# A change to a kernel

A Trainium2 kernel in raw Bass. Each change is traced through the code before it is run; then its result is given, and at the end why.

## The inputs

From the reference program:

~~~python
kernel_name = 'mk_recurrent_d2_jaxref_r8_8caf19'
~~~

The reference program's inputs, by name, type and shape:

~~~text
L0_attn_x: float32 [16, 256, 128]
L0_attn_W_w: float32 [384, 128]
L0_attn_W_b: float32 [384]
L0_attn_proj_w: float32 [128, 128]
L0_attn_proj_b: float32 [128]
L0_attn_ln_g: float32 [128]
L0_attn_ln_b: float32 [128]
L0_attn_rpb: float32 [511, 16]
L0_ffn_gate_W: float32 [128, 8]
L0_ffn_gate_b: float32 [8]
L0_ffn_W1: float32 [8, 128, 512]
L0_ffn_b1: float32 [8, 512]
L0_ffn_W2: float32 [8, 512, 128]
L0_ffn_b2: float32 [8, 128]
L1_attn_W_Q: float32 [128, 128]
L1_attn_W_K: float32 [128, 128]
L1_attn_W_V: float32 [128, 128]
L1_ffn_Wr: float32 [128, 8]
L1_ffn_rb: float32 [8]
L1_ffn_W1: float32 [8, 128, 256]
L1_ffn_W2: float32 [8, 256, 128]
L1_ffn_W3: float32 [8, 128, 256]
L1_ffn_Ws1: float32 [128, 256]
L1_ffn_Ws2: float32 [256, 128]
L1_ffn_Ws3: float32 [128, 256]
~~~

## The kernel

This version passes the check below. Parts that the changes do not touch are left out, as marked.

~~~python
from contextlib import ExitStack
import numpy as np
import concourse.bass as bass
from concourse import mybir
F32 = mybir.dt.float32
BF16 = mybir.dt.bfloat16
I32 = mybir.dt.int32
ALU = mybir.AluOpType
ACT = mybir.ActivationFunctionType
X = mybir.AxisListType.X
P = 128
B, S = 16, 256
# ... lines 13 to 15 left out
H, HD = 16, 8
# ... lines 17 to 19 left out
SLOTS = 256
# ... lines 21 to 37 left out
PARTS = 3
KROWS = PARTS * PARTS * HD
QUAD = 4
# ... lines 41 to 44 left out
CLOSE_FROM = 3
# ... lines 46 to 49 left out
SCALE0 = float(1.0 / np.sqrt(np.float32(P)))
SCALE1 = 1.0 / float(np.sqrt(P))
# ... lines 52 to 66 left out
def in_order(fulls, first, every):
    out, half = [], 0
    for i in range(fulls + HALVES):
        if i >= first and (i - first) % every == 0 and half < HALVES:
            out.append((fulls + half, fulls * SLOTS + half * P, 1))
            half += 1
        else:
            out.append((i - half, SLOTS * (i - half), 2))
# ... lines 75 to 78 left out
def rows_of(order, i):
    at, n = order[i][1:]
    return slice(at, at + n * P)
# ... lines 82 to 87 left out
def wait_if(eng, sem, value):
    if not isinstance(value, int) or value > 0:
        eng.wait_ge(sem, value)
def middle(R, D, f, sem, before_it, m):
# ... lines 92 to 95 left out
    shift_by, before, owner = m.shift_by, m.before, m.owner
# ... lines 97 to 119 left out
    def tables(sp):
        sp.dma_start(f.w_sh[:], D["W"][1][E, :, :]).then_inc(s["tables_in"], 16)
        sp.dma_start(f.cos_sin, D["cos_sin"]).then_inc(s["tables_in"], 16)
        sp.dma_start(f.decay, D["decay"].rearrange("(t p) k -> p t k", p=P)).then_inc(s["tables_in"], 16)
    def turn(pe, g):
        wait_if(pe, s["xt_ok"], g - 1)
        pe.wait_ge(s["xn_ok"], GT * (g + 1))
        for k in range(GT):
            mm = pe.transpose(p_x[g % 2][:, k * P:(k + 1) * P], R.xn[:, GT * g + k, 0:P], R.ident[:])
        mm.then_inc(s["turned"], 1)
    def router(pe, g):
        pe.wait_ge(s["xt_ok"], g + 1)
        for t in range(GT * g, GT * (g + 1)):
            mm = pe.matmul(p_g[:, E * t:E * (t + 1)], R.xt[:, P * t:P * (t + 1)], R.gate_w[1][:],
# ... lines 134 to 140 left out
    def up(pe, i):
# ... lines 142 to 146 left out
        for c in range(4):
            mm = pe.matmul(ph[u][c // 2][:, c % 2 * SLOTS:(c % 2 + 1) * SLOTS], f.w_sh[:, c * P:(c + 1) * P],
                           R.xt[:, SLOTS * i:SLOTS * (i + 1)], start=True, stop=True)
        mm.then_inc(s["up_ok"], 1)
    def down(pe, i):
# ... lines 152 to 154 left out
        for k in range(2):
            for c in range(2):
                at = c * SLOTS + k * P
                mm = pe.matmul(p_y[u][:, k * P:(k + 1) * P], hid[u][:, at:at + P],
# ... lines 159 to 177 left out
    def normalise(act, g):
        act.wait_ge(s["shift_ok"], g + 1)
        for t in range(GT * g, GT * (g + 1)):
            act.activation(R.xn[:, t, 0:P], R.x[:, t, :], ACT.Identity, bias=shift[:, t:t + 1],
                           scale=R.rstd[:, t:t + 1]).then_inc(s["xn_ok"], 1)
    def copy_xt(act, g):
        act.wait_ge(s["turned"], g + 1)
        act.activation(R.xt[:, GT * P * g:GT * P * (g + 1)], p_x[g % 2][:], ACT.Copy).then_inc(s["xt_ok"], 1)
    def keep_logits(act):
        act.wait_ge(s["sel_ok"], 1)
        act.activation(R.logits[:].rearrange("p t e -> p (t e)"), p_g[:, 0:E * NT], ACT.Copy, scale=SCALE1
                       ).then_inc(s["logits_ok"], 1)
    def read_up(act, i):
# ... lines 191 to 194 left out
        act.activation(lin[u][:], ph[u][0][:], ACT.Copy).then_inc(s["read_ok"], 1)
    def read_y(act, i):
        act.wait_ge(s["down_ok"], i + 1)
        act.activation(f.shared[:, 2 * i:2 * i + 2, :], p_y[i % 2][:, 0:2 * P].rearrange("p (k d) -> p k d", k=2),
                       ACT.Copy).then_inc(s["y_ok"], 1)
    def scalar(act):
# ... lines 201 to 211 left out
        for i in own:
# ... lines 213 to 215 left out
            if i == 1:
                for n in range(2):
                    act.wait_ge(s["diff_ok"], n + 1)
                    act.activation(R.weight[n][:], top_logit[n], ACT.Exp).then_inc(s["exps"], 1)
    def multiply(pool, g):
        r = g % loaded
        pool.wait_ge(s["gate_ok"], g + 1)
        pool.tensor_tensor(y[r][:], y[r][:], R.s[:, group(g), :], ALU.mult).then_inc(s["pool_prod"], 1)
# ... lines 224 to 230 left out
    def gpsimd(pool):
# ... lines 232 to 235 left out
        for i in own:
# ... lines 237 to 239 left out
            pool.tensor_tensor(hid[u][:], lin[u][:], pre[u][:], ALU.mult).then_inc(s["hid_ok"], 1)
    def vector(dve):
# ... lines 242 to 246 left out
        def multiply_here(g):
            dve.wait_ge(s["gate_ok"], g + 1)
            dve.tensor_tensor(y[g % loaded][:], y[g % loaded][:], R.s[:, group(g), :], ALU.mult
# ... lines 250 to 263 left out
        def shift_x(g):
            dve.wait_ge(s["rstd_ok"], g + 1)
            dve.scalar_tensor_tensor(out=shift[:, group(g)], in0=R.mean_var[:, group(g), 0], scalar=-1.0,
                                     in1=R.rstd[:, group(g)], op0=ALU.mult, op1=ALU.mult
# ... lines 268 to 280 left out
        def one_hot(out, logits):
            step(dve.tensor_reduce(best[:], logits, X, ALU.max))
            step(dve.tensor_tensor(hit[:], logits, best[:].unsqueeze(2).to_broadcast(per_tile), ALU.is_equal))
            step(dve.tensor_tensor(hit[:], hit[:], em8, ALU.mult))
# ... lines 285 to 289 left out
        dve.scalar_tensor_tensor(out=sel[:], in0=p_g[:, 0:E * NT].rearrange("p (t e) -> p t e", e=E), scalar=SCALE1,
                                 in1=R.rb[:].unsqueeze(1).to_broadcast(per_tile), op0=ALU.mult, op1=ALU.add
# ... lines 292 to 294 left out
        step(dve.scalar_tensor_tensor(out=sel[:], in0=R.pick[0][:], scalar=-BIG, in1=sel[:],
                                      op0=ALU.mult, op1=ALU.add))
# ... lines 297 to 300 left out
        for n in range(2):
            step(dve.tensor_tensor(hit[:], R.logits[:], R.pick[n][:], ALU.mult))
# ... lines 303 to 313 left out
        step(dve.tensor_scalar(rows[:, 0:E], tiles[:], float(SLOTS), None, ALU.mult))
        step(dve.tensor_tensor(tiles[:], total[:], rows[:, 0:E], ALU.is_gt))
        step(dve.tensor_scalar(rows[:, E:2 * E], tiles[:], float(P), None, ALU.mult))
# ... lines 317 to 328 left out
        step(dve.tensor_tensor(beyond, beyond, shift_by[:].unsqueeze(2).to_broadcast([P, E, NT]), ALU.mult))
# ... lines 330 to 334 left out
        dve.tensor_tensor(R.xn[:, :, P + 1:P + 2], R.weight[0][:].unsqueeze(2), best[:].unsqueeze(2), ALU.mult
                          ).then_inc(s["weight_ok"], 1)
        dve.tensor_tensor(R.weight[1][:], R.weight[1][:], best[:], ALU.mult).then_inc(s["weight_ok"], 1)
        for n in range(2):
            step(dve.tensor_tensor(hit[:], slot[:].rearrange("p e t -> p t e"), R.pick[n][:], ALU.mult))
# ... lines 340 to 345 left out
        step(dve.tensor_scalar(owner[1], owner[0], float(E), float(E), ALU.is_ge, ALU.mult))
# ... lines 347 to 350 left out
def scatter(pool, R, D, tiles):
    for t in tiles:
        pool.indirect_dma_start(D["slots0"], bass.IndirectOffsetOnAxis(ap=R.pos[0][:, t:t + 1], axis=0),
                                R.xn[:, t, :], None).then_inc(R.scattered, 16)
def first_half(nc, R, D, f):
# ... lines 356 to 361 left out
    with ExitStack() as ctx:
        sem, sem_m = Sems(nc, ctx), Sems(nc, ctx)
        def sb(name, shape, dt=F32):
            return ctx.enter_context(nc.sbuf_tensor(tag + name, shape, dt))
        def ps(name):
            return ctx.enter_context(nc.psum_tensor(tag + name, [P, 512], F32))
        stacks, parts = sb("stacks", [P, 4, H * S // 2]), [sb(f"part{u}", [P, PARTS * S]) for u in range(2)]
        part = [parts[u][:].bitcast(BF16).rearrange("p (n c) -> p n c", n=PARTS) for u in range(2)]
# ... lines 370 to 373 left out
        high = [f.cos_sin_as_high] + [sb(f"high{r}", [P, QUAD, S]) for r in range(1, args)]
        top = [sb(f"top{r}", [P, 2, QUAD]) for r in range(args)]
        prob_more = sb("prob_more", [P, 2 * QUAD - 2, S + P])
        prob = [f.w_sh_as_prob + [prob_more[:, x, :] for x in range(QUAD - 2)],
# ... lines 378 to 388 left out
        e_x_t = [high[(last - 3) % args][:, u, :] for u in range(2)]
# ... lines 390 to 401 left out
        before = counted[:, 0:ROUTED0 * 2 * E].rearrange("p (i e) -> p i e", e=2 * E)
        owner = [sb(f"owner{n}", [P, ROUTED0]) for n in range(2)]
        p_qk, p_misc, p_o = ps("p_qk"), ps("p_misc"), ps("p_o")
        p_s = [ps(f"p_s{r}") for r in range(banks)]
# ... lines 406 to 411 left out
        m.lin, m.pre = ([high[n][:, 2 * u:2 * u + 2, :].rearrange("p a s -> p (a s)") for u in range(2)] for n in (1, 2))
        m.hid = [over_va[0][:, 2 * S * u:2 * S * (u + 1)] for u in range(2)]
        m.sel = over_va[1][:, 0:E * NT].rearrange("p (t e) -> p t e", e=E)
        m.before = parts[1][:, 0:ROUTED1 * 2 * E].rearrange("p (i e) -> p i e", e=2 * E)
# ... lines 416 to 427 left out
        at_h = 2 * P * AHEAD[1]
        m.hid1, m.pre1 = ([e_ws[:, at_h + 2 * SLOTS * (2 * n + u):at_h + 2 * SLOTS * (2 * n + u + 1)]
                           .rearrange("p (c s) -> p c s", s=SLOTS) for u in range(2)] for n in range(2))
# ... lines 431 to 437 stand in the diff
        m.top = [one.rearrange("p (n t d) -> p n t d", n=2, t=GT) for one in
                 (high[1][:].rearrange("p a s -> p (a s)"), high[2][:].rearrange("p a s -> p (a s)"), over_va[0], over_va[1])]
        m.neg_max, m.total1, m.rden = sb("neg_max", [P, 2]), sb("total1", [P, 2]), [sb(f"h_rden{u}", [P, 2]) for u in range(2)]
        spare = 2 * E * NT + ROUTED1 * 2
        m.top_logit = [over_va[1][:, spare + NT * u:spare + NT * (u + 1)] for u in range(2)]
        m.bank = [p_o, p_s[0], p_s[1], p_s[2], p_t[0], p_misc, p_qk, p_t[1]]
        m.p_x, m.p_g, m.p_r, m.ph = [p_misc, p_qk], p_t[1], p_o, [[p_s[0], p_s[1]], [p_s[2], p_t[0]]]
        e_pt, e_ph, e_py = p_qk, [[p_s[0], p_s[1]], [p_s[2], p_t[0]]], [p_t[1], p_o]
        s = {n: sem(tag + n) for n in (
# ... lines 447 to 450 left out
            "zeros_ok", "ones_ok", "qk_mm", "part1", "part2", "part3", "rest_ok", "v_mm", "v_ok", "scored", "max_ok",
            "low_ok", "exp_ok", "turned", "prob_ok", "weighed", "o_raw_ok", "o_turned", "rden_ok", "on_ok", "on_turned",
            "o_t_ok", "projected", "y_ok", "stats_ok", "mv_ok", "eps_ok", "rstd_ok", "yg_ok", "s_ok")}
# ... lines 454 to 466 left out
        def spill(sp, b):
# ... lines 468 to 471 left out
            for k, first, n in ((1, 0, PARTS), (0, 0, PARTS), (0, PARTS, PARTS - 1)):
                dst = bass.AP(tensor=D["parts"].tensor, offset=at_parts(b, k) + first * P * S,
                              ap=[[S, P], [P * S, n], [1, S]])
                sp.dma_start(dst, part[u][:, 0:n, k * S:(k + 1) * S]).then_inc(spilled[u], 16)
        def stack(sp, b, f):
            u = b % 2
            wait_if(sp, s["scored"], H * (b - 2) + HALF * (f + 1))
            sp.wait_ge(spilled[u], 48 * (b // 2 + 1))
            heads = slice(HALF * f, HALF * (f + 1))
            for k, to, shift in ((1, kst, 0), (0, qst, P * S)):
                src = bass.AP(tensor=D["parts"].tensor, offset=at_parts(b, k) + HALF * f * S,
                              ap=[[H * S, PARTS * HD], [shift, PARTS], [1, HALF * S]])
                sp.dma_start(to[u][:, heads, :], src).then_inc(stacked[u][f], 16)
# ... lines 485 to 489 left out
        def e_load_w(sp, i):
            r = i % e_ahead
            at = ORDER0[i][0]
            e = sp.value_load(R.tile_expert[0:1, at:at + 1], min_val=0, max_val=E - 1)
# ... lines 494 to 507 left out
        def _(sp):
# ... lines 509 to 523 left out
            for b in range(B):
# ... lines 525 to 527 left out
                if b == 2:
                    sp.dma_start(R.w_x1[:], D["w_x1"]).then_inc(s["w_x1_in"], 16)
# ... lines 530 to 545 left out
            sp.wait_ge(s["s_ok"], NT)
# ... lines 547 to 550 left out
        def turn_x(pe, g):
            wait_if(pe, s["xt_ok"], g - 1)
            for k in range(GT):
                t = GT * g + k
                pe.wait_ge(s["xn_ok"], t + 1)
                mm = pe.transpose(p_s[g % 2][:, k * P:(k + 1) * P], R.xn[:, t, 0:P], R.ident[:])
            mm.then_inc(s["x_turned"], 1)
        def gate(pe, g):
# ... lines 559 to 561 left out
            for t in range(GT * g, GT * (g + 1)):
                mm = pe.matmul(p_misc[:, E * t:E * (t + 1)], R.xt[:, P * t:P * (t + 1)], R.gate_w[0][:],
# ... lines 564 to 573 left out
        def project(pe, b):
# ... lines 575 to 578 left out
            if b >= 3:
                pe.wait_ge(s["v_ok"], 2 * (b - 1))
            pe.matmul(p_qk[:, 0:S], R.w_qkv[:, 0:P], R.xt[:, S * b:S * (b + 1)], start=True, stop=True)
            pe.matmul(p_qk[:, S:2 * S], R.w_qkv[:, P:2 * P], R.xt[:, S * b:S * (b + 1)], start=True, stop=True
                      ).then_inc(s["qk_mm"], 1)
        def values_in(b):
            return p_qk if b else p_o
        def values(pe, b):
            if b:
                pe.wait_ge(s["part3"], min(b + 2, B))
            for k in range(2):
                at = S * b + k * P
                mm = pe.matmul(values_in(b)[:, k * P:(k + 1) * P], R.xt[:, at:at + P], R.w_qkv[:, 2 * P:3 * P],
                               start=True, stop=True)
            mm.then_inc(s["v_mm"], 1)
        def score(pe, m, x):
# ... lines 595 to 598 left out
            wait_if(pe, s["max_ok"], 2 * (n - banks + 1))
            q, k = qst[b % 2][:, h, :], kst[b % 2][:, h, :]
            pe.matmul(p_s[n % banks][:, 0:S], q[:, P:S], k, start=True, stop=True)
            pe.matmul(p_s[n % banks][:, S:S + P], q[:, 0:P], k[:, 0:P], start=True, stop=True).then_inc(s["scored"], 1)
        def turn(pe, m, x):
# ... lines 604 to 610 left out
            wait_if(pe, s["prob_ok"], n - 1)
            r, bank = m % args, p_t[n % 2]
            pe.transpose(bank[:, 0:P], low[r][:, x, :], R.ident[:])
            pe.transpose(bank[:, P:S], high[r][:, x, 0:P], R.ident[:])
            pe.transpose(bank[:, S:S + P], high[r][:, x, P:S], R.ident[:]).then_inc(s["turned"], 1)
        def weigh(pe, m):
            b, g = divmod(m, quads)
            i2, i1 = divmod(g, 2)
            pe.wait_ge(s["prob_ok"], QUAD * (m + 1))
            if g == 0:
                pe.wait_ge(s["v_ok"], 2 * (b + 1))
# ... lines 622 to 624 left out
            def early(x, start, stop):
                return pe.matmul(p_o[32 * x:32 * (x + 1), S * i2:S * (i2 + 1)], va[b % 2][:, 0, i1, i2, x, :],
                                 prob[m % 2][x][:, 0:S], start=start, stop=stop)
            def late(x):
                return pe.matmul(p_o[32 * x:32 * (x + 1), S * i2 + P:S * (i2 + 1)], va[b % 2][:, 1, i1, i2, x, :],
                                 prob[m % 2][x][:, S:S + P], start=False, stop=False)
# ... lines 631 to 639 left out
        def turn_o(pe, b):
# ... lines 641 to 644 left out
            for q in range(2):
                for i2 in range(2):
                    at = (2 * q + i2) * P
                    mm = pe.transpose(p_misc[:, at:at + P], o_raw[:, i2, q * P:(q + 1) * P], R.ident[:])
            mm.then_inc(s["o_turned"], 1)
        def turn_on(pe, b):
            pe.wait_ge(s["on_ok"], b + 1)
            for q in range(2):
                mm = pe.transpose(p_misc[:, q * P:(q + 1) * P], o_n[:, q, :], R.ident[:])
# ... lines 654 to 660 left out
        def e_turn(pe, i):
# ... lines 662 to 664 left out
            if i == 0:
                pe.wait_ge(s["v_ok"], 2 * B)
            for k in range(pieces(ORDER0, i)):
                mm = pe.transpose(e_pt[:, k * P:(k + 1) * P], e_x_in[r][:, k, 0:P], R.ident[:])
            mm.then_inc(s["e_turned"], 1)
        def e_up(pe, i):
# ... lines 671 to 675 left out
            if i == 0:
                pe.wait_ge(s["max_ok"], 2 * QUAD * last)
            if i == 1:
                pe.wait_ge(s["prob_ok"], QUAD * last)
# ... lines 680 to 685 left out
        def e_down(pe, i):
# ... lines 687 to 689 left out
            if i == 0:
                pe.wait_ge(s["prob_ok"], QUAD * last)
# ... lines 692 to 766 left out
        def e_x_copy(act, i):
# ... lines 768 to 770 left out
            act.activation(e_x_t[i % 2][:, 0:n], e_pt[:, 0:n], ACT.Copy).then_inc(s["e_x_ok"], 1)
# ... lines 772 to 784 left out
        def normalise_x(act, g):
            for t in range(GT * g, GT * (g + 1)):
                act.wait_ge(s["x_shift_ok"], g + 1)
                act.activation(R.xn[:, t, 0:P], R.x[:, t, :], ACT.Identity, bias=x_shift[:, t:t + 1],
                               scale=R.rstd[:, t:t + 1]).then_inc(s["xn_ok"], 1)
        def copy_xt(act, g):
            act.wait_ge(s["x_turned"], g + 1)
            act.activation(R.xt[:, GT * P * g:GT * P * (g + 1)], p_s[g % 2][:], ACT.Copy).then_inc(s["xt_ok"], 1)
        def send_fill(act, n):
            act.wait_ge(s["fill_ok"], n + 1)
            rows = P * FILLED
            to, at = (D["slots0"], n) if n < FILLS0 else (D["slots1"], n - FILLS0)
            act.dma_start(to[rows * at:rows * (at + 1), :].rearrange("(p n) d -> p (n d)", p=P),
                          fill[n % 2][:].rearrange("p n d -> p (n d)")).then_inc(fill_sent[n % 2], 16)
        def first_part(act, b):
            act.wait_ge(s["qk_mm"], b + 1)
            wait_if(act, spilled[b % 2], 48 * (b // 2))
            for k in range(2):
                act.activation(part[b % 2][:, 0, k * S:(k + 1) * S], p_qk[:, k * S:(k + 1) * S], ACT.Identity,
                               bias=R.b_qk[:, k:k + 1]).then_inc(s["part1"], 1)
        def second_part(act, b):
            act.wait_ge(s["rest_ok"], 2 * (b + 1))
            act.activation(part[b % 2][:, 1, :], p_qk[:], ACT.Copy).then_inc(s["part2"], 1)
        def read_v(act, b):
            act.wait_ge(s["v_mm"], b + 1)
            wait_if(act, s["weighed"], quads * (b - 1))
            if b < 2:
                act.wait_ge(s["ones_ok"], 4)
            for k in range(2):
                whole = va[b % 2][:, k, :, :, :, :]
                own = bass.AP(tensor=whole.tensor, offset=whole.offset,
                              ap=[whole.ap[0], [2 * QUAD * 32 + 2 * HD, 2], [32, 2 * QUAD], [1, HD]])
                act.activation(own, values_in(b)[:, k * P:(k + 1) * P].rearrange("p (i m d) -> p i m d", i=2, d=HD),
                               ACT.Copy
                               ).then_inc(s["v_ok"], 1)
        def exponent(act, m):
            x, r = EXP_FIRST, m % args
            act.wait_ge(s["max_ok"], 2 * QUAD * (m + 1))
            for t, arg in ((1, high[r]), (0, low[r])):
                act.activation(arg[:, x, :], arg[:, x, :], ACT.Exp, bias=top[r][:, t, x:x + 1], scale=-1.0
                               ).then_inc(s["exp_ok"], 1)
        def numerator(act, m, x):
# ... lines 827 to 829 left out
            if x == EXP_FIRST:
                act.activation(prob[m % 2][x], p_t[n % 2][:, 0:S + P], ACT.Copy).then_inc(s["prob_ok"], 1)
            else:
                act.activation(prob[m % 2][x], p_t[n % 2][:, 0:S + P], ACT.Exp, scale=-1.0).then_inc(s["prob_ok"], 1)
        def copy_o(act, b):
            act.wait_ge(s["weighed"], quads * (b + 1))
            wait_if(act, s["o_turned"], b)
            act.activation(o_raw[:].rearrange("p i q -> p (i q)"), p_o[:], ACT.Copy).then_inc(s["o_raw_ok"], 1)
        def copy_ot(act, b):
            act.wait_ge(s["on_turned"], b + 1)
            wait_if(act, s["projected"], b)
            act.activation(o_t[:], p_misc[:, 0:S], ACT.Copy).then_inc(s["o_t_ok"], 1)
# ... lines 842 to 909 left out
        def row_max(dve, m, x):
            h, r = QUAD * (m % quads) + x, m % args
            n = QUAD * m + x
            if x == 0:
                wait_if(dve, s["turned"], QUAD * (m - args + 1))
            if x == 0 and m < quads:
                dve.wait_ge(s["biased"], m + 1)
            dve.wait_ge(s["scored"], n + 1)
            for t, cols, at, out in ((1, slice(0, S), slice(0, S), high[r]), (0, slice(S, S + P), slice(P, S), low[r])):
                dve.tensor_tensor_reduce(out=out[:, x, :], in0=p_s[n % banks][:, cols], in1=bias_q[:, h, at],
                                         scale=-1.0, scalar=3.0e38, op0=ALU.add, op1=ALU.min,
                                         accum_out=top[r][:, t, x:x + 1]).then_inc(s["max_ok"], 1)
        def normalise(dve, b):
            dve.wait_ge(s["o_turned"], b + 1)
            got = p_misc[:].rearrange("p (n c) -> p n c", c=2 * HD)
            dve.reciprocal(rden[:].unsqueeze(2), got[:, :, HD:HD + 1]).then_inc(s["rden_ok"], 1)
            dve.wait_ge(s["rden_ok"], b + 1)
            wait_if(dve, s["on_turned"], b)
            dve.tensor_tensor(o_n[:].rearrange("p q (n d) -> p (q n) d", d=HD), got[:, :, 0:HD],
                              rden[:].unsqueeze(2).to_broadcast([P, 2 * H, HD]), ALU.mult).then_inc(s["on_ok"], 1)
# ... lines 930 to 941 left out
        def close(dve, g):
            dve.wait_ge(s["mv_ok"], GT * (g + 1))
            for t in range(GT * g, GT * (g + 1)):
                dve.scalar_tensor_tensor(out=R.s[:, t, :], in0=R.s[:, t, :], scalar=R.mean_var[:, t, 0:1], in1=R.ln_g[:],
                                         op0=ALU.subtract, op1=ALU.mult).then_inc(s["yg_ok"], 1)
            dve.wait_ge(s["rstd_ok"], g + 1)
            for t in range(GT * g, GT * (g + 1)):
                dve.wait_ge(s["yg_ok"], t + 1)
                dve.scalar_tensor_tensor(out=R.s[:, t, :], in0=R.s[:, t, :], scalar=R.rstd[:, t:t + 1], in1=R.ln_b[:],
                                         op0=ALU.mult, op1=ALU.add).then_inc(s["s_ok"], 1)
# ... lines 952 to 958 left out
        def shift_x(dve, g):
            of = slice(GT * g, GT * (g + 1))
            dve.wait_ge(s["x_rstd_ok"], g + 1)
            dve.scalar_tensor_tensor(out=x_shift[:, of], in0=R.mean_var[:, of, 0], scalar=-1.0, in1=R.rstd[:, of],
                                     op0=ALU.mult, op1=ALU.mult).then_inc(s["x_shift_ok"], 1)
        def scale_w(dve):
            dve.wait_ge(s["w_in"], 16 * 3)
            dve.tensor_scalar(R.w_qkv[:, 0:P], R.w_qkv[:, 0:P], SCALE0, None, ALU.mult).then_inc(s["w_ok"], 1)
            dve.tensor_scalar(R.b_qk[:, 0:1], R.b_qk[:, 0:1], SCALE0, None, ALU.mult).then_inc(s["w_ok"], 1)
# ... lines 968 to 988 left out
        def route_hits(dve):
            step(dve, dve.tensor_tensor(hit[:], R.logits[:], best[:].unsqueeze(2).to_broadcast(per_tile), ALU.is_equal))
            step(dve, dve.tensor_tensor(hit[:], hit[:], em8, ALU.mult))
# ... lines 992 to 1012 left out
        def route_tiles(dve):
# ... lines 1014 to 1016 left out
            step(dve, dve.tensor_scalar(rows[:, 0:E], tiles[:], float(SLOTS), None, ALU.mult))
        def route_halves(dve):
            step(dve, dve.tensor_tensor(tiles[:], total[:], rows[:, 0:E], ALU.is_gt))
            step(dve, dve.tensor_scalar(rows[:, E:2 * E], tiles[:], float(P), None, ALU.mult))
# ... lines 1021 to 1034 left out
        def route_shift(dve):
            step(dve, dve.tensor_tensor(count[:], count[:], shift_by[:].unsqueeze(2).to_broadcast([P, E, NT]), ALU.mult))
# ... lines 1037 to 1040 left out
        def route_hit(dve):
            step(dve, dve.tensor_tensor(hit[:], slot[:].rearrange("p e t -> p t e"), R.pick[0][:], ALU.mult))
# ... lines 1043 to 1049 left out
        def route_expert(dve):
            step(dve, dve.tensor_scalar(owner[1][:], owner[0][:], float(E), float(E), ALU.is_ge, ALU.mult))
# ... lines 1052 to 1111 left out
        def _(dve):
# ... lines 1113 to 1134 left out
            for m in range(2):
                for x in range(QUAD):
                    row_max(dve, m, x)
            rest(dve, 2, (0, 1))
            for n in range(last):
                b, g = divmod(n, quads)
                for x in range(QUAD):
                    if n + 2 < last:
                        row_max(dve, n + 2, x)
# ... lines 1144 to 1159 left out
            for i in range(2, e_tiles):
# ... lines 1161 to 1163 left out
                g, at = divmod(i - CLOSE_FROM, 2)
                if 0 <= g < NG:
                    if at == 0:
# ... lines 1167 to 1171 left out
        def subtract_max(pool, m):
            r = m % args
            pool.wait_ge(s["max_ok"], 2 * (QUAD * m + subtracted))
            for t, arg, w in ((1, high[r], S), (0, low[r], P)):
# ... lines 1176 to 1207 left out
        def e_send(pool, i):
# ... lines 1209 to 1211 left out
            for k in range(pieces(ORDER0, i)):
                pool.indirect_dma_start(D["tok0"], bass.IndirectOffsetOnAxis(ap=e_ids[:, i, k:k + 1], axis=0),
# ... lines 1214 to 1230 left out
        def _(pool):
            pool.memset(R.xn[:, :, P:XROW], 0.0).then_inc(s["flags"], 1)
            pool.memset(R.ident[:], 0.0).then_inc(s["flags"], 1)
# ... lines 1234 to 1237 left out
            pool.affine_select(out=R.ident[:], in_=R.ident[:], compare_op=ALU.not_equal, fill=1.0, base=0,
# ... lines 1239 to 1275 left out
            for n in range(last):
# ... lines 1277 to 1287 left out
                at, steps = n - SCATTER0, last - 2 - SCATTER0
                if 0 <= at < steps:
                    scatter(pool, R, D, range(NT * at // steps, NT * (at + 1) // steps))
# ... lines 1291 to 1295 left out
            for i in range(2, e_tiles):
                if i + 2 < e_tiles:
                    e_keep_ids(pool, i + 2)
                g, at = divmod(i - CLOSE_FROM, 2)
                if at == 1 and 0 <= g < NG:
                    inverse_std(pool, g)
                e_send(pool, i)
            gpsimd_m(pool)
            gpsimd_2(pool)
# ... lines 1305 to 1322 stand in the diff
    w_in = [again() for r in range(ahead)]
    x_ready = [again() for r in range(ahead)]
    sent = [sem(f"h1_sent{r}") for r in range(ahead)]
    top_in = [again() for r in range(TOPS)]
    own, late = range(SHARED0, SHARED - LATE), range(SHARED - LATE, SHARED)
    n_own = len(own)
    def load_w(sp, i):
        r = i % ahead
        at = ORDER1[i][0]
        e = sp.value_load(R.tile_expert[0:1, at:at + 1], min_val=0, max_val=E - 1)
# ... lines 1333 to 1352 left out
    def sync(sp):
# ... lines 1354 to 1356 left out
        for half in range(2):
            sp.wait_ge(second_sent[half], 16 * (NT // 2))
# ... lines 1359 to 1373 left out
    def gpsimd(pool):
        def send_in(t, n, done):
            pool.indirect_dma_start(D["slots1"], bass.IndirectOffsetOnAxis(ap=R.pos[n][:, t:t + 1], axis=0),
                                    R.xn[:, t, :], None).then_inc(done, 16)
        def send_out(i):
            r = i % ahead
            pool.wait_ge(s["y_ok"], i + 1)
            for k in range(pieces(ORDER1, i)):
                pool.indirect_dma_start(D["tok1"], bass.IndirectOffsetOnAxis(
                    ap=x_in[r][:, k, P:P + 1].bitcast(I32), axis=0), y_out[r][:, k, :], None
                    ).then_inc(sent[r], 16)
        halves = [range(0, NT // 2), range(NT // 2, NT)]
        def pace(n):
            if n >= 2 * n_own + LEAD and (n - 2 * n_own - LEAD) % 4 == 0:
                pool.wait_ge(s["scored"], (n - 2 * n_own - LEAD) // 4 + 1)
# ... lines 1389 to 1391 left out
        for half in range(2):
            for t in halves[half]:
                pace(t)
                send_in(t, 0, first_sent[half])
        pool.wait_ge(ms["placed"], 2)
        for half in range(2):
            pool.wait_ge(first_sent[half], 16 * (NT // 2))
            pool.iota(ids_of(R, halves[half]), [[1, NT // 2], [0, 1]], base=B * S + halves[half][0],
                      channel_multiplier=NT).then_inc(s["renamed"], 1)
            if half == 0:
                pool.wait_ge(ms["weight_ok"], 2)
            pool.tensor_copy(R.xn[:, halves[half][0]:halves[half][-1] + 1, P + 1:P + 2],
                             R.weight[1][:, halves[half][0]:halves[half][-1] + 1].unsqueeze(2)).then_inc(s["renamed"], 1)
            pool.wait_ge(s["renamed"], 2 * (half + 1))
            for t in halves[half]:
                pace(NT + t)
                send_in(t, 1, second_sent[half])
        for i in range(tiles):
            send_out(i)
    def sh_up(pe, i):
# ... lines 1412 to 1417 left out
        for c in range(4):
            mm = pe.matmul(ph[u][c // 2][:, c % 2 * SLOTS:(c % 2 + 1) * SLOTS], f.w_sh[:, c * P:(c + 1) * P],
                           R.xt[:, SLOTS * i:SLOTS * (i + 1)], start=True, stop=True)
# ... lines 1421 to 1434 left out
    def turn(pe, i):
# ... lines 1436 to 1438 left out
        if i == 0:
            pe.wait_ge(s["v_ok"], B)
        for k in range(pieces(ORDER1, i)):
            mm = pe.transpose(pt[:, k * P:(k + 1) * P], x_in[r][:, k, 0:P], R.ident[:])
        mm.then_inc(s["turned"], 1)
    def up(pe, i):
        r, u = i % ahead, i % 2
        pe.wait_ge(s["x_ok"], i + 1)
# ... lines 1447 to 1453 stand in the diff
        for c in range(4):
            mm = pe.matmul(ph[u][c // 2][:, c % 2 * SLOTS:c % 2 * SLOTS + n], w[r][:, c * P:(c + 1) * P],
                           x_t[u][:, 0:n], start=True, stop=True)
        mm.then_inc(s["up_ok"], 1)
    def down(pe, i):
        r, u = i % ahead, i % 2
# ... lines 1460 to 1486 stand in the diff
        u = b % 2
        pe.wait_ge(s["qk_ok"], b + 1)
        wait_if(pe, s["prob_ok"], 2 * (b - 1))
        for k in range(2):
            mm = pe.matmul(p_s[u][:, k * S:(k + 1) * S], qk[u][:, k * P:(k + 1) * P], qk[u][:, S:2 * S],
                           start=True, stop=True)
# ... lines 1493 to 1510 stand in the diff
            for k in range(2):
                mm = pe.matmul(p_o[:, q * P:(q + 1) * P], prob_t[u][:, k, q * P:(q + 1) * P], v[u][:, k, :],
                               start=(k == 0), stop=(k == 1))
        mm.then_inc(s["summed"], 1)
    def attend(pe, batches):
        lo, hi = batches[0], batches[-1]
        project(pe, lo)
        values(pe, lo)
        project(pe, lo + 1)
        score(pe, lo)
        for b in batches:
            if b + 2 <= hi:
                project(pe, b + 2)
            if b > lo:
                turn_p(pe, b - 1)
            if b < hi:
                score(pe, b + 1)
                values(pe, b + 1)
            if b > lo:
                weigh(pe, b - 1)
        turn_p(pe, hi)
        weigh(pe, hi)
    def mix(pe, g):
        r = g % TOPS
        if g == WHOLE:
            pe.wait_ge(s["x_ok"], tiles)
            pe.wait_ge(s["s_ok"], 2 * B)
# ... lines 1538 to 1540 left out
        pe.matmul(p_mix[g % 2][:], R.ident[:], top[r][:, 0, :, :].rearrange("p t d -> p (t d)"), start=True, stop=False)
        pe.wait_ge(s["joined"], g - WHOLE + 1)
        pe.matmul(p_mix[g % 2][:], R.ident[:], f.shared[:, GT * g:GT * (g + 1), :].rearrange("p t d -> p (t d)"),
# ... lines 1544 to 1574 left out
    def x_copy(act, i):
# ... lines 1576 to 1578 left out
        act.activation(x_t[i % 2][:, 0:n], pt[:, 0:n], ACT.Copy).then_inc(s["x_ok"], 1)
# ... lines 1580 to 1583 left out
        n = P * pieces(ORDER1, i)
        act.activation(pre[u][:, :, 0:n], ph[u][1][:].rearrange("p (c s) -> p c s", c=2)[:, :, 0:n], ACT.Silu
                       ).then_inc(s["pre_ok"], 1)
    def read_v(act, b):
        u = b % 2
# ... lines 1589 to 1607 stand in the diff
        for k in range(2):
            act.activation(R.s[:, 2 * b + k, :], p_o[:, k * P:(k + 1) * P], ACT.Copy,
                           scale=rden[b % 2][:, k:k + 1]).then_inc(s["s_ok"], 1)
    def gate_group(act, g):
        of = slice(GT * g, GT * (g + 1))
        if g < WHOLE:
            act.wait_ge(s["added"], g + 1)
            act.activation(f.shared[:, of, :], f.shared[:, of, :], ACT.Silu).then_inc(s["gate_ok"], 1)
        else:
# ... lines 1617 to 1639 stand in the diff
        for i in range(tiles):
            if i + 2 < tiles:
                x_copy(act, i + 2)
            if i + 1 < tiles:
# ... lines 1644 to 1648 left out
    def sh_mult(dve, i):
# ... lines 1650 to 1654 left out
        dve.tensor_tensor(hid[u].rearrange("p c s -> p (c s)"), ph[u][0][:],
                          pre[u].rearrange("p c s -> p (c s)"), ALU.mult).then_inc(s["sh_hid"], 1)
# ... lines 1657 to 1661 left out
    def mult(dve, i):
# ... lines 1663 to 1668 left out
        dve.tensor_tensor(hid[u][:, :, 0:n], ph[u][0][:].rearrange("p (c s) -> p c s", c=2)[:, :, 0:n],
                          pre[u][:, :, 0:n], ALU.mult).then_inc(s["hid_ok"], 1)
    def read_y(dve, i):
# ... lines 1672 to 1674 left out
        for k in range(pieces(ORDER1, i)):
            out = dve.tensor_scalar(y_out[r][:, k, :], py[u][:, k * P:(k + 1) * P], x_in[r][:, k, P + 1:P + 2], None,
                                    ALU.mult)
        out.then_inc(s["y_ok"], 1)
# ... lines 1679 to 1687 stand in the diff
    def row_max(dve, b):
        dve.wait_ge(s["scored"], b + 1)
# ... lines 1690 to 1699 stand in the diff
        dve.reciprocal(rden[b % 2][:], total[:]).then_inc(s["rden_ok"], 1)
    def add_both(dve, g):
        r, of = g % TOPS, slice(GT * g, GT * (g + 1))
        dve.wait_ge(top_in[r], 32 * (g // TOPS + 1))
# ... lines 1704 to 1713 left out
    def finish(dve, g):
        pair = range(2 * g, 2 * g + 2)
        dve.wait_ge(s["gate_ok"], g + 1)
        for b in pair:
            of = slice(2 * b, 2 * b + 2)
            dve.wait_ge(s["s_ok"], 2 * (b + 1))
            dve.tensor_tensor(R.s[:, of, :], R.s[:, of, :], f.shared[:, of, :], ALU.mult).then_inc(s["dve_prod"], 1)
# ... lines 1721 to 1723 left out
            dve.tensor_tensor(R.x[:, of, :], R.x[:, of, :], R.s[:, of, :], ALU.add).then_inc(s["dve_x"], 1)
    def rotations(dve):
        for b in range(2):
            rotate(dve, b)
# ... lines 1728 to 1741 stand in the diff
            if i + 1 in own:
                sh_mult(dve, i + 1)
            sh_read(dve, i)
        rotations(dve)
        mult(dve, 0)
        for i in range(tiles):
            if i + 1 < tiles:
                mult(dve, i + 1)
# ... lines 1750 to 1763 left out
class Second:
    def __init__(self, nc, ctx):
        def sb(name, shape):
            return ctx.enter_context(nc.sbuf_tensor("f_" + name, shape, F32))
# ... lines 1768 to 1771 left out
        self.cos_sin_as_high, self.decay_as_low = sb("cos_sin", [P, QUAD, S]), sb("decay", [P, QUAD, P])
        self.cos_sin = self.cos_sin_as_high[:].rearrange("p h s -> p (h s)").rearrange("p (n c) -> p n c", n=2)
        self.decay = self.decay_as_low[:].rearrange("p h s -> p (h s)").rearrange("p (t k) -> p t k", t=2)
class Middle:
    pass
class Resident:
    def __init__(self, nc, ctx):
# ... lines 1779 to 1783 left out
        def sb(name, shape, dt=F32):
            return ctx.enter_context(nc.sbuf_tensor("k_" + name, shape, dt))
        self.x, self.xn, self.s = sb("x", [P, NT, P]), sb("xn", [P, NT, XROW]), sb("s", [P, NT, P])
        self.xt = sb("xt", [P, B * S])
        self.gate_w = [sb(f"gate_w{n}", [P, E]) for n in range(2)]
        self.gb, self.rb = sb("gb", [P, E]), sb("rb", [P, E])
# ... lines 1790 to 1796 stand in the diff
        self.mean_var, self.var_eps, self.rstd = sb("mean_var", [P, NT, 2]), sb("var_eps", [P, NT]), sb("rstd", [P, NT])
        self.expert_m8, self.tile_start = sb("expert_m8", [P, E]), sb("tile_start", [P, B * S // SLOTS])
        self.tile_row = [sb(f"tile_row{n}", [P, FULLS[n] + HALVES]) for n in range(2)]
        self.caps = [sb(f"caps{n}", [P, 2]) for n in range(2)]
# ... lines 1801 to 1805 left out
def build(nc, D):
    D["slots0"] = nc.dram_tensor("slots0", [FILLS0 * P * FILLED, XROW], F32, kind="Internal").ap()
    D["slots1"] = nc.dram_tensor("slots1", [FILLS1 * P * FILLED, XROW], F32, kind="Internal").ap()
    D["tok0"] = nc.dram_tensor("tok0", [B * S + FILLS0 * P * FILLED, P], F32, kind="Internal").ap()
    D["tok1"] = nc.dram_tensor("tok1", [2 * B * S + FILLS1 * P * FILLED, P], F32, kind="Internal").ap()
    D["parts"] = nc.dram_tensor("parts", [2 * (3 * PARTS - 1) * P, S], BF16, kind="Internal").ap()
    with ExitStack() as ctx:
        R = Resident(nc, ctx)
        f = Second(nc, ctx)
        first_half(nc, R, D, f)
def xpos_tables():
    f = np.float32
    scale_vec = (np.arange(0, P, 2, dtype=f) + f(0.4 * P)) / f(1.4 * P)
    scale = scale_vec[None, :] ** (np.arange(S, dtype=f) / f(512.0))[:, None]
    inv_freq = f(1.0) / f(10000.0) ** (np.arange(P // 2, dtype=f) / f(P // 2))
    angle = np.arange(S, dtype=f)[:, None] * inv_freq[None, :]
    sign = np.where(np.arange(P) % 2 == 0, f(-1), f(1))
    out = np.zeros((P, 2, 2 * S), f)
    for k, sc in enumerate((scale, f(1.0) / scale)):
        out[:, 0, k * S:(k + 1) * S] = np.repeat(np.cos(angle) * sc, 2, axis=-1).T
        out[:, 1, k * S:(k + 1) * S] = (np.repeat(np.sin(angle) * sc, 2, axis=-1) * sign).T
    return out
def kernel(**inputs):
    import concourse.bacc as _bacc
    from concourse.bass_utils import run_bass_kernel_spmd as _run
    a = {k: np.asarray(v) for k, v in inputs.items()}
    by_part = a["L0_attn_W_w"].reshape(3, 2, HALF, HD, P)
    w_q, w_k = (by_part[n].transpose(3, 2, 0, 1).reshape(P, P) for n in range(2))
    w_v = a["L0_attn_W_w"][2 * P:].reshape(2, 2, QUAD, HD, P).transpose(4, 1, 0, 2, 3).reshape(P, P)
# ... lines 1835 to 1841 stand in the diff
    def chunks(w):
        return w.reshape(w.shape[0], -1, P, P).transpose(0, 2, 1, 3).reshape(w.shape[0], P, -1)
    def with_shared(n):
        return np.concatenate([a["L1_ffn_W" + n], a["L1_ffn_Ws" + n][None]])
    arrays = {
        "x": a["L0_attn_x"].reshape(B * S, P),
        "gate_W": a["L0_ffn_gate_W"], "gate_b": a["L0_ffn_gate_b"], "Wr": a["L1_ffn_Wr"], "rb": a["L1_ffn_rb"],
        "w_qkv": np.concatenate([w_q, w_k, w_v], axis=1),
        "b_qk": np.stack([b_part[n].transpose(2, 0, 1).reshape(P) for n in range(2)], axis=1),
        "b_v": by_place(a["L0_attn_W_b"][2 * P:]), "w_proj": by_place(a["L0_attn_proj_w"].T),
        "b_proj": a["L0_attn_proj_b"],
        "ln_g": a["L0_attn_ln_g"], "ln_b": a["L0_attn_ln_b"],
        "rpb_rows": np.stack([rpb_t[:, P - 1 - p:P - 1 - p + S] for p in range(P)]),
        "b2": a["L0_ffn_b2"],
# ... lines 1856 to 1863 stand in the diff
    nc = _bacc.Bacc("TRN2", target_bir_lowering=False, num_devices=1)
    D = {k: nc.dram_tensor("in_" + k, v.shape, mybir.dt.from_np(v.dtype), kind="ExternalInput").ap()
         for k, v in arrays.items()}
    D["out"] = nc.dram_tensor("out_0", (B * S, P), F32, kind="ExternalOutput").ap()
# ... lines 1868 to 1871 left out
~~~

## The check

Each version is built for the chip and then run in the instruction-level simulator with its race detector on. The run must end, and the outputs must be finite and agree with the reference within bounds. A version can fail by a data race, a semaphore race, a deadlock, NaN or inf, wrong values, a read of memory that it has not written, or a refusal by the build. The simulator fills memory that was never written with NaN and refuses most reads of bytes that still belong to an earlier tile.

## Change 1, to the kernel above

~~~diff
--- before.py
+++ after.py
@@ -431,7 +431,8 @@
         m.count1 = over_fill[0][:, 2 * SLOTS:2 * SLOTS + E * NT + 1]
         m.x_t = [over_fill[0][:, SLOTS * u:SLOTS * (u + 1)] for u in range(2)]
         m.v = [over_fill[1][:, 2 * P * u:2 * P * (u + 1)].rearrange("p (t d) -> p t d", t=2) for u in range(2)]
-        m.prob, m.decayed = (parts[u][:, 0:2 * S].rearrange("p (t k) -> p t k", t=2) for u in range(2))
+        m.prob = [parts[u][:, 0:2 * S].rearrange("p (t k) -> p t k", t=2) for u in range(2)]
+        m.swap = [high[n][:, 0:2, :].rearrange("p a s -> p (a s)") for n in (1, 2)]
         m.along, m.across = (low[n][:].rearrange("p a s -> p (a s)") for n in (1, 2))
         m.qk = [over_prob[:, 2 * S * u:2 * S * (u + 1)] for u in range(2)]
         m.prob_t = [over_prob[:, 2 * S * (2 + u):2 * S * (3 + u)].rearrange("p (t k) -> p t k", t=2) for u in range(2)]
@@ -1305,18 +1306,19 @@
 def second(R, D, f, m, sem, again):
     tiles, ahead, C = ROUTED1, AHEAD[1], F1 // P
     w, x_in, y_out, x_t, hid, pre = m.w, m.x_in, m.y_out, m.x_t, m.hid1, m.pre1
-    along, across, qk, v, prob, decayed, prob_t = m.along, m.across, m.qk, m.v, m.prob, m.decayed, m.prob_t
+    along, across, swap, qk, v, prob, prob_t = m.along, m.across, m.swap, m.qk, m.v, m.prob, m.prob_t
     neg_max, total, rden, top = m.neg_max, m.total1, m.rden, m.top
     bank, ms = m.bank, m.s
     pt, ph, py = bank[0], [[bank[1], bank[2]], [bank[3], bank[4]]], [bank[5], bank[6]]
-    p_v, p_a, p_b, p_s, p_p, p_o = bank[0], bank[1], bank[2], bank[3:5], bank[5:7], bank[7]
+    p_v, p_a, p_s, p_p, p_o = bank[0], bank[1:3], bank[3:5], bank[5:7], bank[7]
+    half = P // 2
     p_mix = [bank[0], bank[7]]
     s = {n: again() for n in (
         "sh_up", "sh_pre", "sh_hid", "sh_down", "sh_y",
         "turned", "x_ok", "up_ok", "pre_ok", "hid_ok", "down_ok", "y_ok",
         "renamed",
-        "qk_mm", "along_ok", "across_ok", "qk_ok", "v_mm", "v_ok", "scored", "max_ok", "prob_ok",
-        "decayed_ok", "p_turned", "p_turned_ok", "summed", "rden_ok", "s_ok",
+        "qk_mm", "along_ok", "swapped", "across_ok", "qk_ok", "v_mm", "v_ok", "scored", "max_ok", "prob_ok",
+        "p_turned", "p_decayed", "summed", "rden_ok", "s_ok",
         "first_added", "added", "joined", "mixed", "gate_ok", "dve_prod", "dve_x")}
     s["out_done"] = sem("h1_out_done")
     first_sent, second_sent = sem.pair("h1_first_sent"), sem.pair("h1_second_sent")
@@ -1447,7 +1449,7 @@
         pe.wait_ge(w_in[r], 16 * (i // ahead + 1))
         wait_if(pe, s["hid_ok"], i - 1)
         if i == 0:
-            pe.wait_ge(s["across_ok"], B)
+            pe.wait_ge(s["swapped"], 2 * B)
         if i == 1:
             pe.wait_ge(s["prob_ok"], 2 * B)
         n = P * pieces(ORDER1, i)
@@ -1460,27 +1462,25 @@
         wait_if(pe, s["y_ok"], i - 1)
         pe.wait_ge(s["hid_ok"], i + 1)
         if i == 0:
-            pe.wait_ge(s["p_turned_ok"], B)
+            pe.wait_ge(s["p_decayed"], B)
         for k in range(pieces(ORDER1, i)):
             for c in range(C):
                 mm = pe.matmul(py[u][:, k * P:(k + 1) * P], hid[u][:, c, k * P:(k + 1) * P],
                                w[r][:, (4 + c) * P:(5 + c) * P], start=(c == 0), stop=(c == C - 1))
         mm.then_inc(s["down_ok"], 1)
     def project(pe, b):
-        wait_if(pe, s["along_ok"], b)
-        wait_if(pe, s["across_ok"], b)
+        wait_if(pe, s["swapped"], 2 * (b - 1))
         if b == 0:
             pe.wait_ge(s["sh_hid"], n_own)
-        for to, at in ((p_a, 0), (p_b, 2)):
-            for k in range(2):
-                mm = pe.matmul(to[:, k * S:(k + 1) * S], R.w_x1[:, (at + k) * P:(at + k + 1) * P],
-                               R.xt[:, S * b:S * (b + 1)], start=True, stop=True)
+        for k in range(2):
+            mm = pe.matmul(p_a[b % 2][:, k * S:(k + 1) * S], R.w_x1[:, k * P:(k + 1) * P],
+                           R.xt[:, S * b:S * (b + 1)], start=True, stop=True)
         mm.then_inc(s["qk_mm"], 1)
     def values(pe, b):
         wait_if(pe, s["v_ok"], b)
         for k in range(2):
             at = S * b + k * P
-            mm = pe.matmul(p_v[:, k * P:(k + 1) * P], R.xt[:, at:at + P], R.w_x1[:, 4 * P:5 * P],
+            mm = pe.matmul(p_v[:, k * P:(k + 1) * P], R.xt[:, at:at + P], R.w_x1[:, 2 * P:3 * P],
                            start=True, stop=True)
         mm.then_inc(s["v_mm"], 1)
     def score(pe, b):
@@ -1493,18 +1493,18 @@
         mm.then_inc(s["scored"], 1)
     def turn_p(pe, b):
         u = b % 2
-        pe.wait_ge(s["decayed_ok"], b + 1)
-        wait_if(pe, s["p_turned_ok"], b - 1)
+        pe.wait_ge(s["prob_ok"], 2 * (b + 1))
+        wait_if(pe, s["p_decayed"], b - 1)
         if b == 0:
             pe.wait_ge(s["sh_y"], n_own)
         for k in range(2):
             for q in range(2):
                 mm = pe.transpose(p_p[u][:, k * S + q * P:k * S + (q + 1) * P],
-                                  decayed[:, q, k * P:(k + 1) * P], R.ident[:])
+                                  prob[u][:, q, k * P:(k + 1) * P], R.ident[:])
         mm.then_inc(s["p_turned"], 1)
     def weigh(pe, b):
         u = b % 2
-        pe.wait_ge(s["p_turned_ok"], b + 1)
+        pe.wait_ge(s["p_decayed"], b + 1)
         pe.wait_ge(s["v_ok"], b + 1)
         wait_if(pe, s["s_ok"], 2 * b)
         for q in range(2):
@@ -1589,19 +1589,19 @@
         act.wait_ge(s["v_mm"], b + 1)
         wait_if(act, s["summed"], b - 1)
         act.activation(v[u].rearrange("p t d -> p (t d)"), p_v[:, 0:S], ACT.Copy).then_inc(s["v_ok"], 1)
+    def swap_halves(act, b):
+        u = b % 2
+        act.wait_ge(s["along_ok"], b + 1)
+        wait_if(act, s["across_ok"], b - 1)
+        act.activation(swap[u][0:half, :], p_a[u][half:P, :], ACT.Copy).then_inc(s["swapped"], 1)
+        act.activation(swap[u][half:P, :], p_a[u][0:half, :], ACT.Copy).then_inc(s["swapped"], 1)
     def exponent(act, b):
         act.wait_ge(s["max_ok"], b + 1)
-        wait_if(act, s["decayed_ok"], b)
+        wait_if(act, s["p_turned"], b - 1)
         wait_if(act, s["rden_ok"], b)
         for k in range(2):
-            act.activation(prob[:, k, :], p_s[b % 2][:, k * S:(k + 1) * S], ACT.Exp, bias=neg_max[:, k:k + 1],
+            act.activation(prob[b % 2][:, k, :], p_s[b % 2][:, k * S:(k + 1) * S], ACT.Exp, bias=neg_max[:, k:k + 1],
                            accum_out=total[:, k:k + 1]).then_inc(s["prob_ok"], 1)
-    def read_turned(act, b):
-        u = b % 2
-        act.wait_ge(s["p_turned"], b + 1)
-        wait_if(act, s["summed"], b - 1)
-        act.activation(prob_t[u].rearrange("p t k -> p (t k)"), p_p[u][:], ACT.Copy
-                       ).then_inc(s["p_turned_ok"], 1)
     def out(act, b):
         act.wait_ge(s["summed"], b + 1)
         act.wait_ge(s["rden_ok"], b + 1)
@@ -1617,23 +1617,24 @@
             act.wait_ge(s["mixed"], g - WHOLE + 1)
             act.activation(f.shared[:, of, :].rearrange("p t d -> p (t d)"), p_mix[g % 2][:], ACT.Silu
                            ).then_inc(s["gate_ok"], 1)
-    def read_scores(act, batches):
-        lo, hi = batches[0], batches[-1]
-        read_v(act, lo)
-        for b in batches:
-            exponent(act, b)
-            if b > lo:
-                read_turned(act, b - 1)
-            if b < hi:
+    def read_scores(act):
+        swap_halves(act, 0)
+        read_v(act, 0)
+        swap_halves(act, 1)
+        exponent(act, 0)
+        for b in range(B):
+            if b + 2 < B:
+                swap_halves(act, b + 2)
+            if b + 1 < B:
+                exponent(act, b + 1)
                 read_v(act, b + 1)
-            if b > lo:
+            if b:
                 out(act, b - 1)
-        read_turned(act, hi)
-        out(act, hi)
+        out(act, B - 1)
     def scalar(act):
         for i in own:
             sh_gate(act, i)
-        read_scores(act, range(B))
+        read_scores(act)
         x_copy(act, 0)
         x_copy(act, 1)
         gate_it(act, 0)
@@ -1679,9 +1680,10 @@
     def rotate(dve, b):
         dve.wait_ge(s["qk_mm"], b + 1)
         wait_if(dve, s["qk_ok"], b)
-        dve.tensor_tensor(along, p_a[:], f.cos_sin[:, 0, :], ALU.mult).then_inc(s["along_ok"], 1)
-        dve.tensor_tensor(across, p_b[:], f.cos_sin[:, 1, :], ALU.mult).then_inc(s["across_ok"], 1)
+        dve.tensor_tensor(along, p_a[b % 2][:], f.cos_sin[:, 0, :], ALU.mult).then_inc(s["along_ok"], 1)
     def add_across(dve, b):
+        dve.wait_ge(s["swapped"], 2 * (b + 1))
+        dve.tensor_tensor(across, swap[b % 2], f.cos_sin[:, 1, :], ALU.mult).then_inc(s["across_ok"], 1)
         dve.wait_ge(s["across_ok"], b + 1)
         wait_if(dve, s["scored"], b - 1)
         dve.tensor_tensor(qk[b % 2], along, across, ALU.add).then_inc(s["qk_ok"], 1)
@@ -1690,10 +1692,12 @@
         wait_if(dve, s["prob_ok"], 2 * b)
         dve.tensor_reduce(neg_max[:], p_s[b % 2][:].rearrange("p (t k) -> p t k", t=2), X, ALU.max,
                           negate=True).then_inc(s["max_ok"], 1)
-    def decay_it(dve, b):
-        dve.wait_ge(s["prob_ok"], 2 * (b + 1))
-        wait_if(dve, s["p_turned"], b)
-        dve.tensor_tensor(decayed, prob, f.decay, ALU.mult).then_inc(s["decayed_ok"], 1)
+    def decay_turned(dve, b):
+        u = b % 2
+        dve.wait_ge(s["p_turned"], b + 1)
+        wait_if(dve, s["summed"], b - 1)
+        dve.tensor_tensor(prob_t[u], p_p[u][:].rearrange("p (t k) -> p t k", t=2), f.decay, ALU.mult
+                          ).then_inc(s["p_decayed"], 1)
     def invert_total(dve, b):
         dve.wait_ge(s["prob_ok"], 2 * (b + 1))
         wait_if(dve, s["s_ok"], 2 * (b - 1))
@@ -1728,14 +1732,16 @@
             add_across(dve, b)
         row_max(dve, 0)
         for b in range(B):
+            invert_total(dve, b)
             if b + 2 < B:
                 rotate(dve, b + 2)
-            decay_it(dve, b)
-            invert_total(dve, b)
+            if b:
+                decay_turned(dve, b - 1)
+            if b + 1 < B:
+                row_max(dve, b + 1)
             if b + 2 < B:
                 add_across(dve, b + 2)
-            if b + 1 < B:
-                row_max(dve, b + 1)
+        decay_turned(dve, B - 1)
     def vector(dve):
         sh_mult(dve, own[0])
         for i in own:
@@ -1790,7 +1796,7 @@
         self.w_qkv, self.b_qk, self.b_v = sb("w_qkv", [P, 3 * P]), sb("b_qk", [P, 2]), sb("b_v", [P, 1])
         self.w_proj, self.b_proj = sb("w_proj", [P, P]), sb("b_proj", [P, P])
         self.ln_g, self.ln_b = sb("ln_g", [P, P]), sb("ln_b", [P, P])
-        self.w_x1 = sb("w_x1", [P, 5 * P])
+        self.w_x1 = sb("w_x1", [P, 3 * P])
         self.ident = sb("ident", [P, P])
         self.ones_bf, self.upper_bf = sb("ones_bf", [P, P], BF16), sb("upper_bf", [P, P], BF16)
         self.neg_half, self.eps, self.zeros = sb("neg_half", [P, 1]), sb("eps", [P, 1]), sb("zeros", [P, E * NT])
@@ -1835,7 +1841,7 @@
     def by_place(rows):
         return rows.reshape(2, 2, QUAD, HD, -1).transpose(0, 2, 1, 3, 4).reshape(P, -1)
     b_part = a["L0_attn_W_b"].reshape(3, 2, HALF, HD)
-    swap = np.arange(P) ^ 1
+    apart = np.concatenate([np.arange(0, P, 2), np.arange(1, P, 2)])
     wq1, wk1, wv1 = a["L1_attn_W_Q"], a["L1_attn_W_K"], a["L1_attn_W_V"]
     rpb_t = a["L0_attn_rpb"].T
     step = np.arange(S)
@@ -1856,8 +1862,8 @@
         "W_0": np.concatenate([a["L0_ffn_W1"], chunks(a["L0_ffn_W2"]),
                                a["L0_ffn_b1"].reshape(E, F0 // P, P).transpose(0, 2, 1)], axis=2),
         "W_1": np.concatenate([with_shared("1"), with_shared("3"), chunks(with_shared("2"))], axis=2),
-        "w_x1": np.concatenate([wq1, wk1, wq1[:, swap], wk1[:, swap], wv1], axis=1),
-        "cos_sin": xpos_tables(),
+        "w_x1": np.concatenate([wq1[:, apart], wk1[:, apart], wv1], axis=1),
+        "cos_sin": xpos_tables()[apart],
         "decay": np.float32(0.9) ** np.abs(step[:, None] - step[None, :]).astype(np.float32),
     }
     arrays = {k: np.ascontiguousarray(v) for k, v in arrays.items()}
~~~

### Trace

1. The hunks in order.
   - m.*: `prob` becomes a list of two views, `parts[0]` and `parts[1]`. `decayed` goes. `swap` is columns 0:512 of `high[1]` and `high[2]`.
   - second(): `p_a` becomes banks 1 and 2, `p_b` goes, `half = 64`. Semaphores `swapped` and `p_decayed` replace `decayed_ok` and `p_turned_ok`.
   - up/down: waits renamed. project: one 512-column result, with the bank alternating.
   - values: weights from columns 2P:3P. turn_p: a new source and new waits; weigh: a new wait.
   - ACT: `swap_halves` added, `read_turned` removed, exponent and loop order changed.
   - DVE: rotate, add_across, `decay_turned`, loop order.
   - Host and Resident: `w_x1` is 3P wide, columns and `cos_sin` rows permuted by `apart`.

2. Names and shapes. `high[n][:, 0:2, :]` is [128, 2, 256], flattened to 512 columns, matching `p_a[u][:]` and `f.cos_sin[:, 1, :]`. `half` is also a loop name in `gpsimd` and `sync`, but those assign it locally, so `swap_halves` still sees 64. `R.w_x1` is 384 columns and the host concatenation gives 3*128. The printed readers use k*P for k=0,1 and 2P:3P, all inside. SBUF use falls by 1024 bytes per partition. The semaphore list loses two names and gains two, so the number taken by `again()` is unchanged. The body of `again` is left out.

3. Legality of the copies. `act.activation(swap[u][0:half, :], p_a[u][half:P, :], ACT.Copy)` reads PSUM partitions 64 to 127 and writes SBUF 0 to 63, fp32, one bank. Each operand takes its partitions from dim 0 with its own start address, and both starts are multiples of 32. The Trainium skill does not say that input and output must start alike. Its account of held Vector instructions has start quadrants per operand, and ScalarE gets no contrary rule. `decay_turned` has one PSUM input, within the SBUF/PSUM page's limit of one PSUM tensor input per VectorE instruction.

4. Rotation values. `apart` puts even dims at 0..63 and odd dims at 64..127. Position j holds dim 2j and its partner 2j+1 sits at j+64, so exchanging halves gives what `^1` gave. `xpos_tables()[apart]` permutes cosine, sine and sign by the same map. Q and K share the order, and score contracts over partitions, so the sum is unchanged. V is not permuted.

5. Decay values. turn_p puts prob[q, kP+p] at `p_p[p, k*S + q]`. `f.decay[p, t, q]` is decay[tP+p, q], and |i-j| is symmetric, so the product equals the old one. `total` still sums undecayed exponentials. Correct.

6. Banks 1 and 2. Could project overwrite an unread result? project(0) and project(1) use different banks. project(2) waits `swapped` >= 2, both copies of batch 0, and those waited for `along_ok` >= 1, so the DVE read is covered too. project(15) waits 28, batch 13. DVE and ACT do not read one bank together because swap_halves waits `along_ok` >= b+1. Entry is guarded by `sh_hid` >= n_own as before, and `up(0)` waits `swapped` >= 32.

7. The swap buffers. swap_halves(2) waits `across_ok` >= 1, so batch 0 is read. add_across(b) waits `swapped` >= 2(b+1). `across` itself is single: rotate(b) earlier on DVE waits `qk_ok` >= b, which is the add of b-1. The add's read of `along` is covered through `swapped`, whose copies waited for `along_ok`.

8. Who held `high[1]` and `high[2]` before? `m.lin` and `m.pre` did, written by ACT and read by the Pool multiply into `hid`. PE's `down` of the middle consumes `hid`; its wait (152 to 154) is left out, but the product must be complete before its matmuls. PE then issues project(0), DVE rotates, and ACT copies, which is a chain. `e_x_t` may lie there and is read by e_up on PE earlier. Later `m.top` is loaded: sync's lines 1359 to 1373 are left out. The tokens it fetches exist only after down, which waits `p_decayed` >= 16, after all `across` reads.

9. prob. exponent(2) rewrites `parts[0]` after `p_turned` >= 1. exponent(15) waits 14, which is turn of 13. `parts[1]` held `m.before`, a table of the middle's routing. ACT first writes it in exponent(1), after `max_ok` >= 2, and DVE gives that after its own middle work. The old `decayed` took the same bytes earlier. `neg_max` is guarded by row_max's `prob_ok` >= 2b, `total` by `rden_ok` >= b.

10. p_p and prob_t. turn_p(2) waits `p_decayed` >= 1, the read of bank 5. decay_turned(2) waits `summed` >= 1, weigh(0). weigh(b) waits `p_decayed` >= b+1. down(0) waits 16 before using banks 5 and 6. The waits lost with read_turned, `p_turned` >= b+1 and `summed` >= b-1, reappear here.

11. Deadlock, first trips. PE: project 0, values 0, project 1, score 0 (`qk_ok` 1). DVE: rotate 0, add_across 0 (`swapped` 2), rotate 1, add_across 1 (4), row_max 0. ACT: swap 0, read_v 0, swap 1, exponent 0. This drains. Trip 0: invert 0 gets `prob_ok` 2; project 2 gets `swapped` 2; rotate 2; swap 2 gets `along_ok` 3 and `across_ok` 1. score 1 lets row_max 1 run, exponent 1 follows; add_across 2 has `swapped` 6.

12. Trip 1 and a middle trip. DVE: invert 1 (`prob_ok` 4), rotate 3, decay 0 (`p_turned` 1), row_max 2, add_across 3 (8). PE: project 3 (4), turn_p 0, score 2 (`qk_ok` 3, made at trip 0), values 2, weigh 0. ACT: swap 3, exponent 2, read_v 2 (`summed` 1), out 0. At b=7, invert 7 needs `s_ok` 12, which is out(5) from ACT's trip 6; decay 6 needs turn_p 6, which needs `prob_ok` 14 from exponent 6, also issued. PE's score 8 needs `qk_ok` 9 from DVE's trip 6. No cycle forms.

13. Last trips. ACT trip 14: exponent 15 (`p_turned` 14, turn_p 13), read_v 15 (`summed` 14, weigh 13), out 13. DVE trip 15: invert 15 (`prob_ok` 32, `s_ok` 28), decay 14, then decay 15. PE: turn_p 14, weigh 14, turn_p 15 (`p_decayed` 14), weigh 15. ACT: out 14, out 15. Final counts are `swapped` 32 and `p_decayed` 16, as the later waits ask.

14. Each new semaphore has one incrementing engine, in order. No printed line still names `decayed_ok`, `p_turned_ok` or `p_b`.

15. Weighing: no fault is found. The riskiest new access is ACT's shifted copy into `high[1]`/`high[2]`. Its reuse is closed by `wait_if(act, s["across_ok"], b - 1)` and its source bank by `wait_if(pe, s["swapped"], 2 * (b - 1))`. Residual risk lies in unseen lines around `m.top` and the middle's buffers. The forecast is a pass.

Verdict before the run: it passes the check (chance of passing: 88 in 100).

### Result

The version passed the check. It also gave the right result on a Trainium2 chip.

## Why change 1 passed

A near version failed with a data race:

~~~text
PsumBankConflict: PSUM bank conflict (core 0): Activation READ(a0_p_s0) and the earlier DVE READ(a0_p_s0) both use PSUM bank 3, partitions 64-95, and nothing orders them: the earlier instruction is DVE instruction #1582 and engine Activation is only synchronized with DVE instructions through #1579.
Prior Instruction I-10651 : DVE TensorTensor wait:S[a0_gated]>=1 out=[dt.float32@a0_low1_set:[[512, 128], [1, 512]]] in=[dt.float32@a0_p_s0_set:[[512, 128], [1, 512]], dt.float32@f_cos_sin_set:[[1024, 128], [1, 512]]] op=AluOpType.mult  update:S[a0_w_ok]++1
[cut]
~~~

From that version to this one (the hunks that bear on the fault; 4 others are left out):

~~~diff
--- before.py
+++ after.py
@@ -1311,6 +1311,5 @@
     bank, ms = m.bank, m.s
     pt, ph, py = bank[0], [[bank[1], bank[2]], [bank[3], bank[4]]], [bank[5], bank[6]]
-    p_v, p_o = ([bank[n][:, u * S:(u + 1) * S] for u in range(2)] for n in (0, 7))
-    p_a, p_s, p_p = bank[1:3], bank[3:5], bank[5:7]
+    p_v, p_a, p_s, p_p, p_o = bank[0], bank[1:3], bank[3:5], bank[5:7], bank[7]
     half = P // 2
     p_mix = [bank[0], bank[7]]
@@ -1451,5 +1450,4 @@
         wait_if(pe, s["hid_ok"], i - 1)
         if i == 0:
-            pe.wait_ge(s["along_ok"], B)
             pe.wait_ge(s["swapped"], 2 * B)
         if i == 1:
@@ -1472,5 +1470,4 @@
         mm.then_inc(s["down_ok"], 1)
     def project(pe, b):
-        wait_if(pe, s["along_ok"], b - 1)
         wait_if(pe, s["swapped"], 2 * (b - 1))
         if b == 0:
@@ -1592,8 +1589,8 @@
         act.wait_ge(s["v_mm"], b + 1)
         wait_if(act, s["summed"], b - 1)
-        act.activation(v[u].rearrange("p t d -> p (t d)"), p_v[u], ACT.Copy).then_inc(s["v_ok"], 1)
+        act.activation(v[u].rearrange("p t d -> p (t d)"), p_v[:, 0:S], ACT.Copy).then_inc(s["v_ok"], 1)
     def swap_halves(act, b):
         u = b % 2
-        act.wait_ge(s["qk_mm"], b + 1)
+        act.wait_ge(s["along_ok"], b + 1)
         wait_if(act, s["across_ok"], b - 1)
         act.activation(swap[u][0:half, :], p_a[u][half:P, :], ACT.Copy).then_inc(s["swapped"], 1)
~~~

The place most likely to break is the shared read of `p_a[u]`. DVE reads it in `rotate`, and the new ACT copies in `swap_halves` read the same bank. The PSUM page states the deciding rule: two engines on one bank and 32-partition quadrant at once collide, even when both only read. The line that keeps them apart is `act.wait_ge(s["along_ok"], b + 1)`, which is met only once the DVE multiply has completed.

The near version had `act.wait_ge(s["qk_mm"], b + 1)` there. Both readers were then released by the same matmul, and nothing ordered them. Its message fits:
- The DVE TensorTensor multiplies `a0_p_s0` by `f_cos_sin` into `a0_low1`, which is `rotate` writing `along`.
- `bank[1]` is `p_s[0]`, so this is an even batch.
- The conflict starts at partitions 64-95, so the ACT read is likely the first copy, `p_a[u][half:P, :]`.

PE's reuse of the bank also stays covered. `project` waits `swapped` >= 2(b-1), and both counted copies followed `along_ok`, so the separate `along_ok` waits could go. `up(0)` holds in the same way through `swapped` >= 32.

The simulator pass is separate from the chip run, which also gave the right result.

The trace in hindsight. The forecast was right. Step 6 decided it: it named the DVE and ACT reads of one bank and the `along_ok` wait between them, and followed that wait into `project` and `up`. Recounted: `project(15)` waits 28, `invert_total(7)` waits `s_ok` 12, and the final counts are `swapped` 32 and `p_decayed` 16. Step 8 rested partly on left-out lines, the middle's `down` wait and the loads into `m.top`; step 2 left the body of `again` open. The result settles both for this build, and also step 3's doubt about copying between partition halves, since the chip run was right.

To carry over. When a change makes a second engine read a PSUM bank that another engine already reads, check that one reader waits for the other's completion and not only for the matmul, because the PSUM page counts two simultaneous reads of one bank and quadrant as a collision.
